# A change to a kernel

A Trainium2 kernel in raw Bass. Each change is traced through the code before it is run; then its result is given, and at the end why.

## The inputs

The reference program's inputs, by name, type and shape:

~~~text
x: float32 [8, 112, 512]
ctx_1024: float32 [8, 375, 256]
L0_attn_wq: float32 [512, 512]
L0_attn_wk: float32 [512, 512]
L0_attn_wv: float32 [512, 512]
L0_attn_wo: float32 [512, 512]
L0_xattn_Wq: float32 [512, 2048]
L0_xattn_Wk: float32 [256, 2048]
L0_xattn_Wv: float32 [256, 2048]
L0_xattn_Wo: float32 [2048, 512]
L0_xattn_gq: float32 [128]
L0_xattn_gk: float32 [128]
L0_ffn_gate_w: float32 [8, 512]
L0_ffn_gate_bias: float32 [8]
L0_ffn_shared_gw: float32 [1408, 512]
L0_ffn_shared_dw: float32 [512, 704]
L0_ffn_up_w: float32 [8, 704, 512]
L0_ffn_down_w: float32 [8, 512, 352]
~~~

## The kernel

This version passes the check below. Parts that the changes do not touch are left out, as marked.

~~~python
from contextlib import ExitStack
import concourse.bass as bass
from concourse import mybir
F32 = mybir.dt.float32
F32R = mybir.dt.float32r
U32 = mybir.dt.uint32
ALU = mybir.AluOpType
ACT = mybir.ActivationFunctionType
AX_X = mybir.AxisListType.X
P = 128
BANK = 512
B, T, D = 8, 112, 512
TOK = B * T
DC = D // P
HALF = B // 2
HT = HALF * T
# ... lines 17 to 19 left out
SA_HEADS, SA_DH, WINDOW = 16, 32, 64
# ... lines 21 to 23 left out
XA_HEADS, XA_DH = 16, 128
KV, CD = 375, 256
CC = CD // P
KT_N = 3
KT = KV // KT_N
KVP = KV + 1
PAIRS = XA_HEADS // 2
PW = 2 * XA_DH
# ... lines 32 to 45 stand in the diff
    eng.wait_ge(sem, i * per + n)
def run_slots(eng, slot, head, lag, groups):
# ... lines 48 to 55 left out
def round_high(pool, hi, raw, zero):
    zeros = zero[0:raw.shape[0], 0:1]
    if len(raw.shape) == 3:
        zeros = zeros.unsqueeze(2)
    return pool.tensor_tensor(hi, raw, zeros.broadcast_to(list(raw.shape)), ALU.add)
def three_products(pe, out, st_hi, st_lo, mv_hi, mv_lo, first, last):
    pe.matmul(out, st_hi, mv_hi, start=first, stop=False)
    pe.matmul(out, st_lo, mv_hi, start=False, stop=False)
    return pe.matmul(out, st_hi, mv_lo, start=False, stop=last)
def layer_norm_stages(env, sem, x, rows, tiles, groups=1):
    st, mv, rstd, half = env["ln_stats"], env["ln_mv"], env["ln_rstd"], env["neg_half"]
    ends = [tiles * (g + 1) // groups for g in range(groups)]
    def stat(dve, t):
        dve.bn_stats(st[0:rows, t, :], x[0:rows, t, :]).then_inc(sem["ln_stat"], 1)
        dve.wait_ge(sem["ln_stat"], t + 1)
        dve.bn_aggr(mv[0:rows, t, :], st[0:rows, t, :]).then_inc(sem["ln_mean"], 1)
    def power(pool, g):
# ... lines 73 to 75 left out
        pool.tensor_scalar(part, mv[0:rows, start:end, 1], LN_EPS, None, ALU.add).then_inc(sem["ln_eps"], 1)
        pool.wait_ge(sem["ln_eps"], g + 1)
        pool.tensor_tensor(part, part, half[0:rows, start:end], ALU.pow).then_inc(sem["ln_pow"], 1)
# ... lines 79 to 83 left out
def turn_stages(nc, env, sem, norm_done, banks):
    resid, hi, lo, ident = env["resid"], env["xT_hi"], env["xT_lo"], env["ident"]
    n = len(banks)
    views = [bank[:, 0:DC * P].rearrange("p (c t) -> p c t", c=DC) for bank in banks]
# ... lines 88 to 94 left out
    def high(act, t):
        act.wait_ge(sem["turned"], t + 1)
        act.copy(hi[:, :, t * P:(t + 1) * P], views[t % n]).then_inc(sem["turn_hi"], 1)
    def low(dve, t):
# ... lines 99 to 109 left out
def land_views(nc):
    def views(user, wanted):
        with ExitStack() as es:
            return {n: es.enter_context(nc.sbuf_tensor(f"{user}_{n}", [P] + shape, dt))[:] for n, shape, dt in wanted}
    v = views("land_xa", [("ctx", [B, 2 * CC, KV], F32R), ("wk_raw", [CC, PW], F32),
                          ("wk_hi", [CC, PW], F32R), ("wk_lo", [CC, PW], F32R), ("wq_raw", [DC, PW], F32),
                          ("wq_hi", [DC, PW], F32R), ("wq_lo", [DC, PW], F32R)])
# ... lines 117 to 124 stand in the diff
    wanted = [("qT_hi", [2, TOK], F32R), ("qT_lo", [2, TOK], F32R), ("q_sq", [2, HT], F32), ("k_sq", [KT_N * PW], F32),
              ("k_hat", [KT_N * PW], F32), ("kT_place", [2 * 2 * KVP], F32), ("nat_raw", [2, KT_N * CD], F32)]
    with ExitStack() as es:
        v = {n: es.enter_context(nc.sbuf_tensor("front_" + n, [P] + shape, dt))[:] for n, shape, dt in wanted}
        for n, shape in (("front_banks", [2, BANK]), ("k01_ps", [BANK])):
            v[n] = es.enter_context(nc.psum_tensor("front_" + n, [P] + shape, F32))[:]
        return v
def expert_views(nc):
    F, E, NB = F32, EXPERTS, SLOT_TILES
    pad = 2 * 2 * TOK + 2 * HT + 2 * 2 * KVP + 2 * KT_N * PW - 2 * HC * TOK - 4 * HT
    front = [("h_hi", [HC, TOK], F32R), ("h_lo", [HC, TOK], F32R), ("silu_g", [2, HT], F), ("h_full", [2, HT], F), ("pad", [pad], F),
# ... lines 136 to 138 left out
    blocks = [("x_nat", [2, D], F), ("xb_hi", [D], F32R), ("xb_lo", [D], F32R),
              ("h_blk", [HPAD], F), ("hT", [2 * P], F), ("h3_hi", [P], F32R), ("h3_lo", [P], F32R), ("logitsT", [TOK], F), ("score", [TILES, E], F), ("chosen", [TILES, E], F),
# ... lines 141 to 143 left out
              ("ends", [E], F), ("starts", [E], F), ("passed", [NB, E], F), ("owner_f", [NB], F), ("owner", [NB], U32),
              ("slots_f", [2 * TILES], F), ("slots", [2 * TILES], U32)]
# ... lines 146 to 152 stand in the diff
                v.setdefault(n, es.enter_context(nc.psum_tensor(f"ex_{raw}_{n}", [P] + shape, F32))[:])
    v["logitsT"] = v["logitsT"][0:2 * E]
    v["gate_hi"], v["gate_lo"] = v["gate_hl"][:, :, 0], v["gate_hl"][:, :, 1]
    return v
def self_attention(nc, env, xT, x, ctxT, wvT, w_quads, w_pairs, ctx_nat, gains):
# ... lines 158 to 162 left out
    with ExitStack() as es:
        def sb(name, shape, dt=F32):
# ... lines 165 to 192 left out
        st, mv, rstd, half = env["ln_stats"], env["ln_mv"], env["ln_rstd"], env["neg_half"]
# ... lines 194 to 203 left out
        PROJ_SLOTS = {0: (4, 7), 1: (7, 10), 2: (10, 15), 3: (15, 16)}
# ... lines 205 to 215 left out
        def copies_in(s):
            first, last = PROJ_SLOTS.get(s - 1, (0, 0))
            late = [last - 1] if last > first else []
            first, last = PROJ_SLOTS.get(s, (0, 0))
# ... lines 220 to 222 left out
        def places(buf, q, b):
# ... lines 224 to 226 left out
            at = b % HALF
# ... lines 228 to 231 left out
        def tile_cols(t):
            at = t * P - (HALF * T if t >= HALF else 0)
# ... lines 234 to 246 left out
        def ctx_part(k):
            half, b = divmod(k, HALF)
            return ctx_raw[:, :, b * KV:(b + 1) * KV], half
        @block.sync
        def _(sp):
# ... lines 252 to 282 left out
        def _(pool):
# ... lines 284 to 339 left out
            for k in (6, 7):
                part, _ = ctx_part(k)
# ... lines 342 to 345 left out
        def _(act):
# ... lines 347 to 450 left out
        def _(dve):
# ... lines 452 to 497 left out
            def context_low(k):
                part, _ = ctx_part(k)
# ... lines 500 to 567 left out
        def _(pe):
# ... lines 569 to 614 left out
            def scores(u):
# ... lines 616 to 619 left out
                for r in range(QUAD):
                    rows = slice(r * SA_DH, (r + 1) * SA_DH)
# ... lines 622 to 663 left out
                               wo_part(qk_lo, q), q == 0, q == QUADS - 1).then_inc(sem["y_ready"], 1)
# ... lines 665 to 676 left out
                pe.matmul(tile_bank(b - 1)[:], oT_lo[:, q, cols], wo_part(qk_hi, q), start=False, stop=False).then_inc(sem["y_ready"], 1)
# ... lines 678 to 749 left out
            for t in range(2):
                cols = slice(t * KT, (t + 1) * KT)
                for c in range(CC):
                    mm = three_products(pe, env["k01_ps"][0:KT, t * PW:(t + 1) * PW], ctx[:, 1, c, cols], ctx[:, 1, CC + c, cols],
# ... lines 754 to 764 stand in the diff
    ctx = env["ctx"]
    norm, ahead = env["cross_norm"], env["ex_first"]
    ln_stat, ln_power, ln_apply = layer_norm_stages(env, norm, resid, P, TILES, groups=TILES)
    with ExitStack() as es:
        def sb(name, shape, dt=F32):
            return es.enter_context(nc.sbuf_tensor("xa_" + name, shape, dt))
        def ps(name, shape):
            return es.enter_context(nc.psum_tensor("xa_" + name, shape, F32))
        v = expert_views(nc)
# ... lines 774 to 783 stand in the diff
        top_w, total, mix, over, run = v["top_w"], v["total"], v["mix"], v["over"], v["run"]
        n_tiles, ends, starts, passed = v["n_tiles"], v["ends"], v["starts"], v["passed"]
        owner_f, owner, slots_f, slots = v["owner_f"], v["owner"], v["slots_f"], v["slots"]
        gu_ps, et_ps, ey_ps = v["gu_ps"], v["et_ps"], v["ey_ps"]
        h3_hi, h3_lo = v["h3_hi"], v["h3_lo"]
        THIRD = slice(UNIT_W - D, UNIT_W)
        rest = HID - 2 * P
        first_down_ps = [ey_ps[:, 0], ey_ps[:, 1], gu_ps[:, 0, 0], gu_ps[:, 0, 1], gu_ps[:, 1, 0], gu_ps[:, 1, 1], ey_ps[:, 0]]
        sb("front", [P, FRONT])
# ... lines 793 to 820 left out
        names = """wv_loaded wo_loaded pads_set wv_hi_done wv_lo_done wo_hi_done wo_lo_done
# ... lines 822 to 824 left out
            y_ready y_added nat_raw_1_loaded nat_hi_done nat_lo_done nat_0_stored nat_1_stored nat_0_loaded nat_1_loaded""".split()
        sem = {n: es.enter_context(nc.semaphore("xa_" + n)) for n in names}
        sem.update(env["xa_first"])
# ... lines 828 to 834 stand in the diff
        names_x += [f"got_{k}" for k in range(2 * TILES)]
        xs = {n: es.enter_context(nc.semaphore("ex_" + n)) for n in names_x + LN_SEMS}
        xs.update(env["ex_first"])
# ... lines 838 to 843 stand in the diff
            return 0 if u == 0 else TILES + u - 1
        SPARE = (LAST_U - 2) % RING
        def got_at(n):
            return got[:, n, :] if n < 6 else raw[SPARE][:, (n - 6) * D:(n - 5) * D]
# ... lines 848 to 851 left out
        def split_hi(pool, i, q, name, raw, hi, done, per, count):
            hold(pool, sem[name + "_loaded"], i, 16, 16 * (q + 1))
            hold(pool, sem[done], i, per, count)
            round_high(pool, hi[:], raw[:], env["zero"]).then_inc(sem[name + "_hi_done"], 1)
        def split_lo(dve, i, q, name, raw, hi, lo):
            hold(dve, sem[name + "_hi_done"], i, 1, q + 1)
            dve.tensor_tensor(lo[:], raw[:], hi[:].bitcast(F32), ALU.subtract).then_inc(sem[name + "_lo_done"], 1)
# ... lines 859 to 879 left out
        def joined_cols(j):
            at = j % HALF * 2 * T
# ... lines 882 to 893 left out
        def first_low(eng, c, done):
            eng.wait_ge(sem["k_ready"], 2 * (N - 2 + c // 2))
            eng.wait_ge(xs["up_hi_done"], c + 1)
# ... lines 897 to 899 left out
        def _(sp):
            loads = ((wk_raw, "wk", slice(4 * PW, 6 * PW)), (wv_raw, "wv", slice(6 * PW, 8 * PW)),
                     (wq_raw, "wq", slice(0, 4 * PW)), (wo_raw, "wo", slice(8 * PW, 12 * PW)))
            def load_raw(u):
                if u >= 2:
                    sp.wait_ge(sem["nat_lo_done"], u - 1)
                sp.dma_start(nat_raw[0:KT, u % 2], ctx_nat[u // 2, :, u % 2, :]).then_inc(sem[f"nat_raw_{u % 2}_loaded"], 16)
            def store_nat(u):
                sp.wait_ge(sem["nat_lo_done"], u + 1)
                sp.dma_start(ctx_split[u // 2, :, :, u % 2, :], nat[0:KT, u % 2].bitcast(F32)).then_inc(sem[f"nat_{u % 2}_stored"], 16)
            def load_nat(b, i, u):
                hold(sp, sem["c_ready"], i, B, u - 1)
                sp.dma_start(nat[0:KT, b % 2].bitcast(F32), ctx_split[b // 2, :, :, b % 2, :]).then_inc(sem[f"nat_{b % 2}_loaded"], 16)
            def load_weights(q, name):
                raw, cols = {name: (raw, cols) for raw, name, cols in loads}[name]
                if not isinstance(q, int) or q > 0:
                    sp.wait_ge(sem[name + "_lo_done"], q)
                sp.dma_start(raw[:, :, :].rearrange("p a n -> p (a n)"), w_pairs[q, :, cols]).then_inc(sem[name + "_loaded"], 16)
            def clear(g):
                sp.dma_start(sorted_x.rearrange("(g j p) n -> g p j n", g=CLEARS, p=P)[g],
                             y_sb[:, 0, :].unsqueeze(1).broadcast_to([P, NB // CLEARS, D])).then_inc(xs["cleared"], 16)
# ... lines 921 to 923 left out
            sp.sem_clear(range(ended[0], ended[-1] + 1))
# ... lines 925 to 936 left out
            sp.dma_start(gate_w, gateT).then_inc(xs["gate_loaded"], 16)
            sp.dma_start(gate_b, gate_bias.partition_broadcast(P)).then_inc(xs["gate_loaded"], 16)
# ... lines 939 to 954 left out
            sp.dma_start(raw[0][:, UP], w_units[UNIT_A, :, UP]).then_inc(xs["up_0_loaded"], 16)
            load_nat(2, 0, N - B + 2)
            sp.wait_ge(sem["k_ready"], 2 * (N - B + 3))
            sp.dma_start(raw[0][:, DOWN], w_units[UNIT_A, :, DOWN]).then_inc(xs["down_0_loaded"], 16)
            for u in range(N - B + 3, N):
                load_nat(u % B, 0, u)
            def load_up(u, unit):
                if u == RING:
                    sp.wait_ge(xs["up_lo_v"], 2)
# ... lines 964 to 980 stand in the diff
                    sp.wait_ge(xs["xb_turned"], j - 1)
                sp.dma_start(x_nat[:, j % 2, :], sorted_x[j * P:(j + 1) * P, :]).then_inc(xs[f"x_{j % 2}_loaded"], 16)
            def store_y(j):
                sp.wait_ge(xs["y_taken"], TILES + j + 1)
                sp.dma_start(sorted_y[j * P:(j + 1) * P, :], y_sb[:, j % 2, :]).then_inc(xs[f"y_{j % 2}_stored"], 16)
            for u in (1, 2):
                unit = unit_of(u)
                load_up(u, unit)
                load_down(u, unit)
# ... lines 990 to 1006 left out
            for t in range(TILES):
                sp.wait_ge(xs["ln_done"], t + 1)
                sp.dma_start(flat[t * P:(t + 1) * P, :], resid[:, t, :]).then_inc(xs["stored"], 16)
            sp.wait_ge(xs["stored"], 16 * TILES)
        @block.gpsimd
        def _(pool):
# ... lines 1013 to 1092 left out
                    query_scale(i, m)
            query_scale(0, 0, HALF)
# ... lines 1095 to 1103 stand in the diff
                ln_apply(pool, t)
            ln_apply(pool, 0)
# ... lines 1106 to 1113 left out
            pool.memset(h_blk[:, HID:HPAD], 0.0).then_inc(xs["consts_set"], 1)
# ... lines 1115 to 1117 left out
            for t in range(TILES):
                for k in range(2):
                    at = k * TILES + t
# ... lines 1121 to 1126 left out
            for n in range(GATHERS):
                t, k = divmod(n, 2)
                at = k * TILES + t
                pool.indirect_dma_start(got_at(n), None, sorted_y,
                                        bass.IndirectOffsetOnAxis(ap=slots[:, at:at + 1], axis=0)).then_inc(xs[f"got_{n}"], 16)
# ... lines 1132 to 1134 left out
        def _(act):
            def queries_out(i, p):
# ... lines 1137 to 1140 left out
                act.activation(q_sq[:, h, :], y_ps[:, 0:HT], ACT.Square).then_inc(sem["q_sq_done"], 1)
            def context_high(u):
# ... lines 1143 to 1145 left out
                act.copy(cT_hi[:, :, :, u % 2 * T:(u % 2 + 1) * T], c_view).then_inc(sem["cT_hi_done"], CC)
            def slot(s, i):
                u = s - 3
                if 0 <= u < N:
# ... lines 1150 to 1153 left out
                    for c in range(CC if u in PAIRED else 0):
                        hold(act, sem["c_ready" if c else "c0_ready"], i, B, u + 1)
                        act.copy(cT_hi[:, c, :, u % 2 * T:(u % 2 + 1) * T], c_pair[c][:, 0]).then_inc(sem["cT_hi_done"], 1)
                        if has_pair(u, c):
                            hold(act, sem["cT_lo_done"], i, B, u)
                            act.copy(c_second[:, c], c_pair[c][:, 1]).then_inc(sem["c_second_done"], 1)
# ... lines 1160 to 1165 left out
                if 0 <= u < N:
                    hold(act, sem["kT_ready"], i, B, u + 1)
                    act.copy(kT_hi[:, :, 0:KV], turn_ps[:, :, 0:KV]).then_inc(sem["kT_hi_done"], 1)
# ... lines 1169 to 1173 left out
                if 0 <= u < B:
                    act.wait_ge(sem[f"nat_raw_{u % 2}_loaded"], 16 * (u // 2 + 1))
# ... lines 1176 to 1178 left out
                    act.copy(nat[0:KT, u % 2, 0], nat_raw[0:KT, u % 2]).then_inc(sem["nat_hi_done"], 1)
                u = s - 2
                if 0 <= u < N:
                    hold(act, sem["probsT_ready"], i, B, u + 1)
                    hold(act, sem["c_ready"], i, B, u)
                    act.copy(probsT_hi[0:KT], turn_ps[0:KT, :, 0:KT_N * T]).then_inc(sem["probsT_hi_done"], 1)
# ... lines 1185 to 1194 left out
                if j is not None:
                    hold(act, sem["o_ready"], i, HALF, j + 1)
                    hold(act, sem["y_ready"], i, TILES, TILES * (j // HALF - 1) + min(2 * (j % HALF) + 2, TILES))
                    act.copy(oT_hi[:, :, joined_cols(j)], o_view).then_inc(sem["oT_hi_done"], 1)
# ... lines 1199 to 1201 left out
                if s in (N - 4, N - 3):
                    act.wait_ge(xs["up_0_loaded"], 16)
                    act.wait_ge(sem["k_ready"], 2 * s)
                    for c in (0, 1) if s == N - 4 else (2, 3):
                        act.copy(up_hi[:, c, :], raw[0][:, c * CHUNK:(c + 1) * CHUNK]).then_inc(xs["up_hi_done"], 1)
            act.wait_ge(sem["gain_ready"], 1)
            run_slots(act, slot, HEAD, 0, PAIRS)
            def up_high(u):
# ... lines 1210 to 1234 stand in the diff
                act.wait_ge(xs["y_ready"], TILES + max(j - 1, 0))
                act.copy(down_hi[0:rest, j % 2 * D:(j % 2 + 1) * D], raw[u % RING][0:rest, THIRD]).then_inc(xs["third_hi_done"], 1)
            def hidden_out(j):
                act.wait_ge(xs["h_turned"], j + 1)
                act.copy(hT[:], et_ps[:, 1, 0:2 * P]).then_inc(xs["hT_done"], 1)
                act.copy(h3_hi[0:rest], et_ps[0:rest, 1, 2 * P:3 * P]).then_inc(xs["h3_hi_done"], 1)
            def block_x(j):
# ... lines 1242 to 1244 left out
                act.copy(xb_hi[:], et_ps[:, 0, :]).then_inc(xs["xb_hi_done"], 1)
            def probs_high(u):
                act.wait_ge(sem["probsT_ready"], u + 1)
                act.wait_ge(sem["c_ready"], u)
                act.copy(probsT_hi[0:KT], turn_ps[0:KT, :, 0:KT_N * T]).then_inc(sem["probsT_hi_done"], 1)
            def output_high(j, view):
                act.wait_ge(sem["o_ready"], j + 1)
                act.copy(oT_hi[:, :, joined_cols(j)], view).then_inc(sem["oT_hi_done"], 1)
# ... lines 1253 to 1255 left out
            act.copy(kT_hi[:, :, 0:KV], turn_ps[:, :, 0:KV]).then_inc(sem["kT_hi_done"], 1)
# ... lines 1257 to 1269 left out
            act.wait_ge(sem["y_ready"], TILES * (PAIRS - 1) + TILES - 2)
# ... lines 1271 to 1275 left out
            for g in range(2):
                act.wait_ge(xs["logitsT_ready"], g + 1)
                act.copy(logitsT[:, g * HT:(g + 1) * HT], et_ps[0:2 * E, g, 0:HT]).then_inc(xs["logitsT_copied"], 1)
# ... lines 1279 to 1288 left out
            for j in range(NB):
# ... lines 1290 to 1292 left out
                act.activation(silu_g[:, n % 2, 0:HID], gu_ps[:, n % 2, 0, 0:HID], ACT.Silu).then_inc(xs["silu_done"], 1)
# ... lines 1294 to 1305 left out
        def _(dve):
# ... lines 1307 to 1313 left out
            def square_sum(i, s, second):
# ... lines 1315 to 1317 left out
                at = KT_N * T if second else KVP
# ... lines 1319 to 1358 left out
                    hold(dve, sem["y_ready"], i, TILES, tiles_by(u))
# ... lines 1360 to 1416 left out
            dve.wait_ge(sem["gain_ready"], 1)
            first_square_sums()
# ... lines 1419 to 1427 stand in the diff
                if j >= 1:
                    dve.wait_ge(xs["up_ready"], UPS + j)
# ... lines 1430 to 1436 stand in the diff
                count[0] += 1
# ... lines 1438 to 1480 left out
            def weigh():
# ... lines 1482 to 1486 left out
                step(dve.reciprocal(total[:, 1, :], total[:, 0, :]))
# ... lines 1488 to 1507 stand in the diff
                dve.wait_ge(xs["y_ready"], n + 1)
                if base == 0:
                    dve.wait_ge(xs[f"scattered_{t}"], 32)
                if base > 0:
                    dve.wait_ge(xs["combined"], 2 * t + 2)
                bank = first_down_ps[t] if base == 0 else ey_ps[:, n % 2, :]
                dve.tensor_tensor(resid[:, t, :], resid[:, t, :], bank, ALU.add).then_inc(xs["y_taken"], 1)
            def take(j):
                n = TILES + j
                dve.wait_ge(xs["y_ready"], n + 1)
# ... lines 1518 to 1521 left out
                dve.tensor_copy(y_sb[:, j % 2, :], ey_ps[:, n % 2, :]).then_inc(xs["y_taken"], 1)
            def third_low(j):
                u = j + 1
                part = down_hi[0:rest, j % 2 * D:(j % 2 + 1) * D]
                dve.wait_ge(xs["third_hi_done"], j + 1)
                dve.tensor_tensor(down_lo[0:rest, j % 2 * D:(j % 2 + 1) * D], raw[u % RING][0:rest, THIRD], part.bitcast(F32),
                                  ALU.subtract).then_inc(xs["third_lo_done"], 1)
            def hidden_third_low(j):
                dve.wait_ge(xs["h3_hi_done"], j + 1)
                dve.tensor_tensor(h3_lo[0:rest], et_ps[0:rest, 1, 2 * P:3 * P], h3_hi[0:rest].bitcast(F32),
                                  ALU.subtract).then_inc(xs["h3_lo_done"], 1)
            def combine(n):
                t, k = divmod(n, 2)
                dve.wait_ge(xs[f"got_{n}"], 16)
                dve.wait_ge(xs["y_taken"], t + 1)
                if k == 1:
                    dve.wait_ge(xs["combined"], n)
                dve.scalar_tensor_tensor(out=resid[:, t, :], in0=got_at(n), scalar=mix[:, k, t:t + 1],
                                         in1=resid[:, t, :], op0=ALU.mult, op1=ALU.add).then_inc(xs["combined"], 1)
# ... lines 1541 to 1548 left out
            def add(t, bank):
                dve.wait_ge(sem["y_ready"], TILES * (PAIRS - 1) + t + 1)
                dve.tensor_tensor(resid[:, t, :], resid[:, t, :], bank[:], ALU.add).then_inc(sem["y_added"], 1)
# ... lines 1552 to 1642 left out
        def _(pe):
# ... lines 1644 to 1659 left out
            def turn_squares(i, s, second):
# ... lines 1661 to 1663 left out
                at, b = KT_N * T if second else KVP, m % 2 * 2 + second
# ... lines 1665 to 1742 left out
            def slot(s, i):
# ... lines 1744 to 1750 left out
                if 0 <= u < N:
# ... lines 1752 to 1757 left out
                    for h in range(2):
                        for t in range(KT_N):
                            at = (2 * t + h) * XA_DH
# ... lines 1761 to 1773 left out
                        mm.then_inc(sem["y_ready"], 1)
# ... lines 1775 to 1844 left out
            def places():
# ... lines 1846 to 1851 left out
                              picked[:, t, :].unsqueeze(1).broadcast_to([P, later, E]), start=False, stop=(t == TILES - 2))
                pe.matmul(et_ps[:, 1, 0:TILES * E], every[:], picked[:].rearrange("p t e -> p (t e)"), start=True,
# ... lines 1854 to 1868 stand in the diff
                mm.then_inc(xs["up_ready"], 1)
            def dense_down(unit, t, base):
                n = base + t
                if t == 0:
                    pe.wait_ge(xs["down_lo_done"], unit + 1)
                    pe.wait_ge(xs["h_lo_done"], unit * UPS + HC)
                if t == HT // P:
                    pe.wait_ge(xs["h_lo_done"], unit * UPS + UPS)
                if base == 0:
                    bank = first_down_ps[t]
                    if t in (2, 4):
                        pe.wait_ge(xs["mul_done"], UPS - 2 + t // 2)
                    if t == TILES - 1:
                        pe.wait_ge(xs["y_taken"], 1)
                else:
# ... lines 1884 to 1893 stand in the diff
                if j >= 1:
                    pe.wait_ge(xs["xb_lo_done"], j)
# ... lines 1896 to 1898 left out
            def block_up(j):
                u, n = j + 1, UPS + j
                pe.wait_ge(xs["mul_done"], n - 1)
                if j < 2:
                    pe.wait_ge(xs["y_taken"], 2 * j + 4)
# ... lines 1904 to 1906 left out
                for d in range(DC):
                    x_hi, x_lo = xb_hi[:, d * P:(d + 1) * P], xb_lo[:, d * P:(d + 1) * P]
                    for half in range(2):
                        w = slice(half * HID, (half + 1) * HID)
                        w_lo = slice(d * CHUNK + half * HID, d * CHUNK + (half + 1) * HID)
# ... lines 1912 to 1914 left out
            def turn_hidden(j):
                pe.wait_ge(xs["mul_done"], UPS + j + 1)
                if j >= 1:
                    pe.wait_ge(xs["hT_done"], j)
                    pe.wait_ge(xs["h3_lo_done"], j)
# ... lines 1920 to 1922 left out
            def block_down(j):
                u, n = j + 1, TILES + j
                pe.wait_ge(xs["hT_done"], j + 1)
                pe.wait_ge(xs[f"down_{u % RING}_loaded"], 16 * (u // RING + 1))
                pe.wait_ge(xs["y_taken"], n - 1)
# ... lines 1928 to 1930 left out
                pe.wait_ge(xs["h3_lo_done"], j + 1)
                pe.wait_ge(xs["third_lo_done"], j + 1)
                third = slice(j % 2 * D, (j % 2 + 1) * D)
                three_products(pe, ey_ps[:, n % 2, :], h3_hi[0:rest], h3_lo[0:rest], down_hi[0:rest, third], down_lo[0:rest, third],
                               False, True).then_inc(xs["y_ready"], 1)
            def output(t, bank):
# ... lines 1937 to 1940 left out
                mm.then_inc(sem["y_ready"], 1)
# ... lines 1942 to 1953 left out
            for h in range(2):
                for t in range(KT_N):
                    at = (2 * t + h) * XA_DH
# ... lines 1957 to 2012 left out
            for j in range(NB):
# ... lines 2014 to 2017 left out
                    dense_down(0, TILES - 1, 0)
# ... lines 2019 to 2026 stand in the diff
            block_down(NB - 1)
            for k in range(1, UPS):
# ... lines 2029 to 2035 stand in the diff
    with ExitStack() as es:
        def sb(name, shape, dt=F32):
            return es.enter_context(nc.sbuf_tensor(name, shape, dt))
        env = {
            "resid": sb("resid", [P, TILES, D]),
            "xT_hi": sb("xT_hi", [P, DC, TOK], F32R),
            "xT_lo": sb("xT_lo", [P, DC, TOK], F32R),
            "ident": sb("ident", [P, P]),
            "neg_half": sb("neg_half", [P, 8]),
            "ones": sb("ones", [P, 2]),
            "zero": sb("zero", [P, 1]),
            "ln_stats": sb("ln_stats", [P, B, 6]),
            "ln_mv": sb("ln_mv", [P, B, 2]),
            "ln_rstd": sb("ln_rstd", [P, B]),
        }
        env["gain_in"], env["gain"] = sb("gain_in", [P, 2]), sb("gain", [P, 1])
        env.update(land_views(nc))
        sb("land", [P, LAND_XA])
        for n in ("k_ss", "k_ms", "k_inv", "sum_eps"):
            env[n] = sb(n, [P, 2 * KT_N])
        env.update(front_views(nc))
# ... lines 2057 to 2063 stand in the diff
    from concourse.bass_utils import run_bass_kernel_spmd
    a = {k: np.asarray(v) for k, v in inputs.items()}
    def chunks(w):
        return w.reshape(w.shape[0] // P, P, w.shape[1]).transpose(1, 0, 2)
# ... lines 2068 to 2070 left out
    for q in range(QUADS):
        rows = slice(q * P, (q + 1) * P)
# ... lines 2073 to 2075 left out
    for q in range(PAIRS):
        cols = slice(q * PW, (q + 1) * PW)
        pairs.append(np.concatenate([chunks(a["L0_xattn_Wq"][:, cols]).reshape(P, -1),
                                     chunks(a["L0_xattn_Wk"][:, cols]).reshape(P, -1),
                                     chunks(a["L0_xattn_Wv"][:, cols]).reshape(P, -1),
                                     chunks(a["L0_xattn_Wo"][cols]).reshape(P, -1)], axis=1))
    shared_gw, shared_dw = a["L0_ffn_shared_gw"], a["L0_ffn_shared_dw"]
    def unit(up, down):
# ... lines 2084 to 2093 stand in the diff
        "ctxT": chunks(ctx.reshape(B * KV, CD).T),
        "ctx_nat": ctx.reshape(B // 2, 2, KT_N, KT, CD).transpose(0, 3, 1, 2, 4).reshape(B // 2, KT, 2, KT_N * CD),
        "wvT": chunks(a["L0_attn_wv"].T),
        "w_quads": np.stack(quads),
        "w_pairs": np.stack(pairs),
        "gains": np.stack([a["L0_xattn_gq"], a["L0_xattn_gk"]], axis=1),
# ... lines 2100 to 2105 stand in the diff
    aps = [nc.dram_tensor(k, v.shape, mybir.dt.from_np(v.dtype), kind="ExternalInput").ap() for k, v in arrays.items()]
    out = nc.dram_tensor("out", (B, T, D), F32, kind="ExternalOutput").ap()
    decoder_layer(nc, *aps, out)
    r = run_bass_kernel_spmd(nc, [arrays], core_ids=[0])
    return r.results[0]["out"]
~~~

## The check

Each version is built for the chip and then run in the instruction-level simulator with its race detector on. The run must end, and the outputs must be finite and agree with the reference within bounds. A version can fail by a data race, a semaphore race, a deadlock, NaN or inf, wrong values, a read of memory that it has not written, or a refusal by the build. The simulator fills memory that was never written with NaN and refuses most reads of bytes that still belong to an earlier tile.

## Change 1, to the kernel above

~~~diff
--- before.py
+++ after.py
@@ -32,14 +32,17 @@
 XA_SCALE = float(XA_DH) ** -0.5
 EXPERTS, HID, SHARED = 8, 352, 704
 UNITS_E = EXPERTS + SHARED // HID
-HID_TILES = [(0, P), (P, P), (2 * P, HID - 2 * P)]
-HC = len(HID_TILES)
+HC = -(-HID // P)
 UPS = 2 * HC
 TILES = TOK // P
 UNIT_W = DC * 2 * HID + HC * D
 CHUNK = 2 * HID
 SLOT_TILES = 2 * TOK // P + EXPERTS - 1
 HPAD = HC * P
+WIDE = 2 * HPAD
+WIDE_W = DC * WIDE + HC * D
+HALF_P = P // 2
+FIRST_HID = SHARED - HPAD
 def hold(eng, sem, i, per, n):
     if isinstance(i, int) and i * per + n <= 0:
         return
@@ -117,8 +120,9 @@
     v.update(views("land_sa", [("pad", [LAND_CTX], F32), ("w_raw", [2, 2, D], F32), ("wv_raw", [DC, D], F32)]))
     v.update(views("land_wv", [("half", [LAND_CTX // 2], F32), ("wv_hi", [DC, D], F32R), ("wv_lo", [DC, D], F32R)]))
     v.update(views("land_low", [("low_0", [UNIT_W], F32R)]))
-    v.update(views("land_ex", [("raw_0", [UNIT_W], F32), ("up_hi", [DC, CHUNK], F32R), ("up_lo", [DC, CHUNK], F32R),
+    v.update(views("land_ex", [("raw_0", [UNIT_W], F32), ("up_wide", [DC, WIDE], F32R), ("up_lo", [DC, CHUNK], F32R),
                                ("down_hi", [HC * D], F32R), ("down_lo", [HC * D], F32R), ("got", [6, D], F32)]))
+    v["up_hi"] = v["up_wide"][:, :, 0:CHUNK]
     return v
 FRONT = 2 * 2 * TOK + 2 * HT + 2 * KT_N * PW
 def front_views(nc):
@@ -146,7 +150,7 @@
     v = {}
     for raw, dt in (("raw", F32), ("low", F32R)):
         with ExitStack() as es:
-            for n, shape, kind in front + [(raw, [2, UNIT_W], dt)] + blocks:
+            for n, shape, kind in front + [(raw, [2, WIDE_W], dt)] + blocks:
                 part = es.enter_context(nc.sbuf_tensor(f"ex_{raw}_{n}", [P] + shape, kind))[:]
                 v.setdefault(n, part)
             for n, shape in (("gu_ps", [2, 2, BANK]), ("et_ps", [2, BANK]), ("ey_ps", [2, BANK])):
@@ -754,11 +758,11 @@
                                         env["wk_hi"][:, c, :], env["wk_lo"][:, c, :], c == 0, c == CC - 1)
             mm.then_inc(first["k_ready"], 1)
     return sorted(handle.num for handle in sem.values())
-def cross_and_experts(nc, env, w_pairs, ctx_nat, ctx_split, gateT, gate_bias, w_units, sorted_x, sorted_y, out, ended):
+def cross_and_experts(nc, env, w_pairs, ctx_nat, ctx_split, gateT, gate_bias, w_units, w_last, sorted_x, sorted_y, out, ended):
     LAG, HEAD = 5, B + 4
     N = PAIRS * B
     E, NB = EXPERTS, SLOT_TILES
-    UNIT_A, UNIT_B = EXPERTS, EXPERTS + 1
+    UNIT_A = EXPERTS
     LAST_U = NB + 1
     RING = 3
     resid, xT_hi, xT_lo, ident = env["resid"], env["xT_hi"], env["xT_lo"], env["ident"]
@@ -774,10 +778,11 @@
         h_hi, h_lo, silu_g, h_full, y_sb = v["h_hi"], v["h_lo"], v["silu_g"], v["h_full"], v["y_sb"]
         gate_w, gate_b, gate_hi, gate_lo, gate_hl = (v[n] for n in "gate_w gate_b gate_hi gate_lo gate_hl".split())
         before, every, iota_e, level, upto, iota_j = (v[n] for n in "before every iota_e level upto iota_j".split())
+        assert LAST_U % 2 == 0 and LAST_U % RING == 1
         raw = [env["raw_0"], v["raw"][:, 0], v["raw"][:, 1]]
         low = [env["low_0"], v["low"][:, 0], v["low"][:, 1]]
         up_hi, up_lo, down_hi, down_lo, got = (env[n] for n in "up_hi up_lo down_hi down_lo got".split())
-        high = [up_hi, up_lo]
+        high, up_wide = [up_hi, up_lo], env["up_wide"]
         x_nat, xb_hi, xb_lo, h_blk, hT, logitsT = v["x_nat"], v["xb_hi"], v["xb_lo"], v["h_blk"], v["hT"], v["logitsT"]
         score, chosen, onehot, weighed = v["score"], v["chosen"], v["onehot"], v["weighed"]
         picked, slot_of, top_v, top_i, top_f = v["picked"], v["slot_of"], v["top_v"], v["top_i"], v["top_f"]
@@ -828,7 +833,7 @@
         names_x = """gate_loaded consts_set more_consts gate_hi_done gate_lo_done logitsT_ready logitsT_copied logits_ready logits_added
             logits_exp router places_ready owner_ready slots_ready cleared xb_turned xb_hi_done xb_lo_done
             up_ready silu_done mul_done h_hi_done h_lo_done h_turned
-            hT_done h3_hi_done h3_lo_done third_hi_done third_lo_done y_ready y_taken y_stored combined stored""".split()
+            hT_done h3_hi_done h3_lo_done third_hi_done third_lo_done last_up_loaded y_ready y_taken y_stored combined stored""".split()
         names_x += [f"{part}_{k}_loaded" for part in ("up", "down") for k in range(1, RING)]
         names_x += [f"x_{k}_loaded" for k in range(2)] + [f"y_{k}_stored" for k in range(2)]
         names_x += [f"scattered_{t}" for t in range(TILES)]
@@ -838,6 +843,14 @@
         out_stat, out_power, out_apply = layer_norm_stages(env, xs, resid, P, TILES, groups=TILES)
         GATHERS = 2 * TILES
         UP, DOWN = slice(0, DC * CHUNK), slice(DC * CHUNK, UNIT_W)
+        UP_LAST, DOWN_LAST = slice(0, DC * WIDE), slice(DC * WIDE, WIDE_W)
+        def rows_of(unit, c):
+            return slice(HALF_P, P) if (unit, c) == (0, HC - 1) else slice(0, P)
+        def up_cols(u, c):
+            n = WIDE if u == LAST_U else CHUNK
+            return slice(c * n, (c + 1) * n)
+        def high_of(u, c):
+            return up_wide[:, c, :] if u == LAST_U else high[u % 2][:, c, :]
         def ups_before(u):
             return 0 if u == 0 else min(UPS + u - 1, UPS + NB)
         def downs_before(u):
@@ -964,17 +977,25 @@
                     sp.wait_ge(xs["up_lo_g"], 2)
                 if u > RING:
                     sp.wait_ge(xs["up_ready"], ups_before(u - RING + 1))
-                sp.dma_start(raw[u % RING][:, UP], w_units[unit, :, UP]).then_inc(xs[f"up_{u % RING}_loaded"], 16)
+                if u == LAST_U:
+                    sp.dma_start(raw[u % RING][:, UP], w_last[:, UP]).then_inc(xs[f"up_{u % RING}_loaded"], 16)
+                else:
+                    sp.dma_start(raw[u % RING][:, UP], w_units[unit, :, UP]).then_inc(xs[f"up_{u % RING}_loaded"], 16)
             def load_down(u, unit):
                 if u == RING:
                     sp.wait_ge(xs["down_lo_done"], 1)
                 if u > RING:
                     sp.wait_ge(xs["y_ready"], downs_before(u - RING + 1))
-                sp.dma_start(raw[u % RING][:, DOWN], w_units[unit, :, DOWN]).then_inc(xs[f"down_{u % RING}_loaded"], 16)
+                if u == LAST_U:
+                    sp.dma_start(raw[u % RING][:, UP.stop:UP_LAST.stop], w_last[:, UP.stop:UP_LAST.stop]).then_inc(
+                        xs["last_up_loaded"], 16)
+                    sp.dma_start(raw[u % RING][:, DOWN_LAST], w_last[:, DOWN_LAST]).then_inc(xs[f"down_{u % RING}_loaded"], 16)
+                else:
+                    sp.dma_start(raw[u % RING][:, DOWN], w_units[unit, :, DOWN]).then_inc(xs[f"down_{u % RING}_loaded"], 16)
             sp.wait_ge(xs["owner_ready"], 1)
             def unit_of(u):
                 if u == LAST_U:
-                    return UNIT_B
+                    return None
                 return sp.value_load(owner[0:1, u - 1:u], min_val=0, max_val=EXPERTS - 1)
             def load_x(j):
                 if j >= 2:
@@ -1095,9 +1116,9 @@
             run_slots(pool, slot, HEAD, 0, PAIRS)
             def up_low(u):
                 for c in (2, 3):
-                    cols = slice(c * CHUNK, (c + 1) * CHUNK)
+                    cols = up_cols(u, c)
                     pool.wait_ge(xs["up_hi_done"], DC * u + c + 1)
-                    pool.tensor_tensor(low[u % RING][:, cols], raw[u % RING][:, cols], high[u % 2][:, c, :].bitcast(F32),
+                    pool.tensor_tensor(low[u % RING][:, cols], raw[u % RING][:, cols], high_of(u, c).bitcast(F32),
                                        ALU.subtract).then_inc(xs["up_lo_g"], 1)
             def normalise(t):
                 ln_power(pool, t)
@@ -1210,25 +1231,27 @@
                 act.wait_ge(xs[f"up_{u % RING}_loaded"], 16 * (u // RING + 1))
                 act.wait_ge(xs["up_ready"], ups_before(max(u - 1, 1)))
                 for c in range(DC):
-                    act.copy(high[u % 2][:, c, :], raw[u % RING][:, c * CHUNK:(c + 1) * CHUNK]).then_inc(xs["up_hi_done"], 1)
+                    if u == LAST_U and c == DC - 1:
+                        act.wait_ge(xs["last_up_loaded"], 16)
+                    act.copy(high_of(u, c), raw[u % RING][:, up_cols(u, c)]).then_inc(xs["up_hi_done"], 1)
             def down_high(unit, u):
                 act.wait_ge(xs[f"down_{u % RING}_loaded"], 16 * (u // RING + 1))
                 if unit == 1:
                     act.wait_ge(xs["y_ready"], TILES + NB)
-                act.copy(down_hi, raw[u % RING][:, DOWN]).then_inc(xs["down_hi_done"], 1)
+                act.copy(down_hi, raw[u % RING][:, DOWN_LAST if u == LAST_U else DOWN]).then_inc(xs["down_hi_done"], 1)
             def silu(k, base):
-                m = HID_TILES[k % HC][1]
+                rows = rows_of(min(base, 1), k % HC)
                 act.wait_ge(xs["up_ready"], base + k + 1)
                 if base + k >= 2:
                     act.wait_ge(xs["mul_done"], base + k - 1)
-                act.activation(silu_g[0:m, (base + k) % 2, :], gu_ps[0:m, (base + k) % 2, 0, 0:HT], ACT.Silu).then_inc(xs["silu_done"], 1)
+                act.activation(silu_g[rows, (base + k) % 2, :], gu_ps[0:P - rows.start, (base + k) % 2, 0, 0:HT], ACT.Silu).then_inc(xs["silu_done"], 1)
             def hidden_high(unit, k):
                 g, c = divmod(k, HC)
-                m = HID_TILES[c][1]
+                rows = rows_of(unit, c)
                 act.wait_ge(xs["mul_done"], k + 1 if unit == 0 else UPS + NB + k + 1)
                 if unit == 1 and k == 0:
                     act.wait_ge(xs["y_ready"], TILES)
-                act.copy(h_hi[0:m, c, g * HT:(g + 1) * HT], h_full[0:m, k % 2, :]).then_inc(xs["h_hi_done"], 1)
+                act.copy(h_hi[rows, c, g * HT:(g + 1) * HT], h_full[rows, k % 2, :]).then_inc(xs["h_hi_done"], 1)
             def third_high(j):
                 u = j + 1
                 act.wait_ge(xs[f"down_{u % RING}_loaded"], 16 * (u // RING + 1))
@@ -1419,9 +1442,9 @@
             run_slots(dve, slot, HEAD, 0, PAIRS)
             def up_low(u, *chunks):
                 for c in chunks or (0, 1):
-                    cols = slice(c * CHUNK, (c + 1) * CHUNK)
+                    cols = up_cols(u, c)
                     dve.wait_ge(xs["up_hi_done"], DC * u + c + 1)
-                    dve.tensor_tensor(low[u % RING][:, cols], raw[u % RING][:, cols], high[u % 2][:, c, :].bitcast(F32),
+                    dve.tensor_tensor(low[u % RING][:, cols], raw[u % RING][:, cols], high_of(u, c).bitcast(F32),
                                       ALU.subtract).then_inc(xs["up_lo_v"], 1)
             def block_low(j):
                 dve.wait_ge(xs["xb_hi_done"], j + 1)
@@ -1430,7 +1453,7 @@
                 dve.tensor_tensor(xb_lo[:], et_ps[:, 0, :], xb_hi[:].bitcast(F32), ALU.subtract).then_inc(xs["xb_lo_done"], 1)
             def down_low(unit, u):
                 dve.wait_ge(xs["down_hi_done"], unit + 1)
-                dve.tensor_tensor(down_lo, raw[u % RING][:, DOWN], down_hi.bitcast(F32),
+                dve.tensor_tensor(down_lo, raw[u % RING][:, DOWN_LAST if u == LAST_U else DOWN], down_hi.bitcast(F32),
                                   ALU.subtract).then_inc(xs["down_lo_done"], 1)
             count = [0]
             def step(ins):
@@ -1488,20 +1511,19 @@
                 for k in range(2):
                     step(dve.tensor_tensor(mix[:, k, :], top_w[:, k, :], total[:, 1, :], ALU.mult))
             def gated(k, base):
-                m = HID_TILES[k % HC][1]
+                rows = rows_of(min(base, 1), k % HC)
                 n = base + k
                 dve.wait_ge(xs["silu_done"], n + 1)
                 shared = k if base == 0 else UPS + k
                 if shared >= 2:
                     dve.wait_ge(xs["h_lo_done"], shared - 1)
-                dve.tensor_tensor(h_full[0:m, k % 2, :], silu_g[0:m, n % 2, :], gu_ps[0:m, n % 2, 1, 0:HT],
+                dve.tensor_tensor(h_full[rows, k % 2, :], silu_g[rows, n % 2, :], gu_ps[rows, n % 2, int(rows.start == 0), 0:HT],
                                   ALU.mult).then_inc(xs["mul_done"], 1)
             def hidden_low(unit, k):
                 g, c = divmod(k, HC)
-                m = HID_TILES[c][1]
-                cols = slice(g * HT, (g + 1) * HT)
+                rows, cols = rows_of(unit, c), slice(g * HT, (g + 1) * HT)
                 dve.wait_ge(xs["h_hi_done"], unit * UPS + k + 1)
-                dve.tensor_tensor(h_lo[0:m, c, cols], h_full[0:m, k % 2, :], h_hi[0:m, c, cols].bitcast(F32),
+                dve.tensor_tensor(h_lo[rows, c, cols], h_full[rows, k % 2, :], h_hi[rows, c, cols].bitcast(F32),
                                   ALU.subtract).then_inc(xs["h_lo_done"], 1)
             def add_shared(t, base):
                 n = base + t
@@ -1854,15 +1876,14 @@
                           stop=True).then_inc(xs["places_ready"], 1)
             def dense_up(k, base, w_hi, w_lo, between=None):
                 g, c = divmod(k, HC)
-                at, m = HID_TILES[c]
                 n = base + k
                 if n >= 2:
                     pe.wait_ge(xs["mul_done"], n - 1)
                 cols = slice(g * HT, (g + 1) * HT)
-                for half in range(2):
-                    w = slice(half * HID + at, half * HID + at + m)
+                for half in range(1 if (base, c) == (0, HC - 1) else 2):
+                    w = slice((2 * c + half) * P, (2 * c + half + 1) * P)
                     for d in range(DC):
-                        mm = three_products(pe, gu_ps[0:m, n % 2, half, 0:HT], w_hi[:, d, w], w_lo[:, d, w],
+                        mm = three_products(pe, gu_ps[:, n % 2, half, 0:HT], w_hi[:, d, w], w_lo[:, d, w],
                                             xT_hi[:, d, cols], xT_lo[:, d, cols], d == 0, d == DC - 1)
                         if between is not None and (half, d) == (1, 1):
                             between()
@@ -1884,10 +1905,10 @@
                     bank = ey_ps[:, n % 2, :]
                     pe.wait_ge(xs["y_taken"], n - 1)
                 cols = slice(t * P, (t + 1) * P)
-                for c, (_, m) in enumerate(HID_TILES):
-                    w = slice(c * D, (c + 1) * D)
-                    mm = three_products(pe, bank, h_hi[0:m, c, cols], h_lo[0:m, c, cols],
-                                        down_hi[0:m, w], down_lo[0:m, w], c == 0, c == HC - 1)
+                for c in range(HC):
+                    w, rows = slice(c * D, (c + 1) * D), rows_of(unit, c)
+                    mm = three_products(pe, bank, h_hi[rows, c, cols], h_lo[rows, c, cols], down_hi[rows, w], down_lo[rows, w],
+                                        c == 0, c == HC - 1)
                 mm.then_inc(xs["y_ready"], 1)
             def turn_block(j):
                 pe.wait_ge(xs[f"x_{j % 2}_loaded"], 16 * (j // 2 + 1))
@@ -2019,8 +2040,8 @@
                 else:
                     block_down(j - 1)
                 turn_hidden(j)
-            last_hi = high[LAST_U % 2]
-            last_lo = low[LAST_U % RING][:, UP].rearrange("p (a n) -> p a n", a=DC)
+            last_hi = up_wide
+            last_lo = low[LAST_U % RING][:, UP_LAST].rearrange("p (a n) -> p a n", a=DC)
             pe.wait_ge(xs["up_lo_v"], 2 * (LAST_U + 1))
             pe.wait_ge(xs["up_lo_g"], 2 * (LAST_U + 1))
             dense_up(0, UPS + NB, last_hi, last_lo)
@@ -2029,7 +2050,7 @@
                 dense_up(k, UPS + NB, last_hi, last_lo)
             for t in range(TILES):
                 dense_down(1, t, TILES + NB)
-def decoder_layer(nc, xT, x, ctxT, ctx_nat, wvT, w_quads, w_pairs, gains, gateT, gate_bias, w_units, out):
+def decoder_layer(nc, xT, x, ctxT, ctx_nat, wvT, w_quads, w_pairs, gains, gateT, gate_bias, w_units, w_last, out):
     sorted_x = nc.dram_tensor("sorted_x", (SLOT_TILES * P, D), F32, kind="Internal").ap()
     sorted_y = nc.dram_tensor("sorted_y", (SLOT_TILES * P, D), F32, kind="Internal").ap()
     ctx_split = nc.dram_tensor("ctx_split", (B // 2, KT, 2, 2, KT_N * CD), F32, kind="Internal").ap()
@@ -2057,7 +2078,7 @@
         for group, wanted in (("cross_norm", LN_SEMS + TURN_SEMS), ("xa_first", XA_FIRST_SEMS), ("ex_first", EX_FIRST_SEMS)):
             env[group] = {n: es.enter_context(nc.semaphore(f"{group}_{n}")) for n in wanted}
         ended = self_attention(nc, env, xT, x, ctxT, wvT, w_quads, w_pairs, ctx_nat, gains)
-        cross_and_experts(nc, env, w_pairs, ctx_nat, ctx_split, gateT, gate_bias, w_units, sorted_x, sorted_y, out, ended)
+        cross_and_experts(nc, env, w_pairs, ctx_nat, ctx_split, gateT, gate_bias, w_units, w_last, sorted_x, sorted_y, out, ended)
 def kernel(**inputs):
     import numpy as np
     import concourse.bacc as bacc
@@ -2084,10 +2105,15 @@
         tail = np.zeros((HC * P - HID, D), down.dtype)
         return np.concatenate([chunks(up).reshape(P, -1), chunks(np.concatenate([down, tail], axis=0)).reshape(P, -1)], axis=1)
     units = [unit(a["L0_ffn_up_w"][e].T, a["L0_ffn_down_w"][e].T) for e in range(EXPERTS)]
-    for s in range(SHARED // HID):
-        rows = slice(s * HID, (s + 1) * HID)
-        gu = np.concatenate([shared_gw[SHARED:][rows], shared_gw[:SHARED][rows]], axis=0)
-        units.append(unit(gu.T, shared_dw.T[rows]))
+    gate_up = np.stack([shared_gw[SHARED:].T, shared_gw[:SHARED].T], axis=1)
+    def interleaved(rows):
+        return np.concatenate([gate_up[:, :, c:min(c + P, rows.stop)].reshape(D, -1) for c in range(rows.start, rows.stop, P)], axis=1)
+    whole, half = FIRST_HID // P * P, FIRST_HID % P
+    up = np.concatenate([interleaved(slice(0, FIRST_HID)), np.zeros((D, CHUNK - 2 * FIRST_HID), shared_gw.dtype)], axis=1)
+    down = np.concatenate([shared_dw.T[:whole], np.zeros((P - half, D), shared_dw.dtype), shared_dw.T[whole:FIRST_HID]], axis=0)
+    units.append(np.concatenate([chunks(up).reshape(P, -1), chunks(down).reshape(P, -1)], axis=1))
+    last = np.concatenate([chunks(interleaved(slice(FIRST_HID, SHARED))).reshape(P, -1),
+                           chunks(shared_dw.T[FIRST_HID:]).reshape(P, -1)], axis=1)
     arrays = {
         "xT": chunks(x.reshape(TOK, D).T),
         "x_rows": x.reshape(TILES, P, D).transpose(1, 0, 2),
@@ -2100,6 +2126,7 @@
         "gateT": chunks(a["L0_ffn_gate_w"].T),
         "gate_bias": a["L0_ffn_gate_bias"],
         "w_units": np.stack(units),
+        "w_last": last,
     }
     arrays = {"in_" + k: np.ascontiguousarray(v) for k, v in arrays.items()}
     nc = bacc.Bacc("TRN2", target_bir_lowering=False, num_devices=1)
~~~

### Trace

1. Hunks in order.
 - Constants: `HID_TILES` goes; HC stays 3 and HPAD 384; WIDE=768, WIDE_W=4*768+1536=4608, HALF_P=64, FIRST_HID=320 come in.
 - `land_views`: `up_hi` becomes a strided view of `up_wide` [4,768].
 - `expert_views`: ring slots 1 and 2 grow from 4352 to 4608 words.
 - Signatures, the `UNIT_B` removal, an assert, the name `up_wide`, the semaphore `last_up_loaded`, helpers `rows_of`, `up_cols`, `high_of`.
 - SP `load_up` and `load_down`: the last unit comes from `w_last` in three DMAs.
 - Pool, ACT and DVE: `up_low`, `up_high`, `down_high`, `down_low`, `silu`, `hidden_high`, `gated`, `hidden_low` take new slices.
 - PE: `dense_up`, `dense_down`, `last_hi`, `last_lo`.
 - Host: interleaved gate/up columns and the new array `w_last`.

2. Host layout. `gate_up` is [D,2,704], gate first. `interleaved(slice(0,320))` yields 256+256+128=640 columns; the zero block adds 704-640=64, so the width is 704. Down has 256 rows, 64 zero rows, then rows 256 to 319: 384 rows. The unit is 2816+1536=4352 wide, so `np.stack` accepts it. `last`: 320, 448 and 576 each give 256 columns, 768 in all; down rows 320 to 703 are 384. Width 4608 equals WIDE_W. The dict order ends `w_units`, `w_last`, and both signatures have the two in that order. Every shared column appears once.

3. First shared unit on PE. k=0: c=0, slices 0:128 and 128:256, gate and up. k=2: c=2, only half 0, slice 512:640, so 64 gate columns land on partitions 0-63 and 64 up columns on 64-127 of bank `gu_ps[:,0,0]`. k=5 is the same on `gu_ps[:,1,0]`. `silu` reads `gu_ps[0:64]` and writes `silu_g[64:128]`. `gated` takes `silu_g[64:128]` and `gu_ps[64:128, n % 2, 0]`, since `int(rows.start == 0)` is 0. Gate and up of one hidden unit meet on one partition. Only one tensor input of that DVE operation is in PSUM.

4. Is an ACT output at partition 64 from an input at 0 legal? Both starts are quadrant multiples and 64 partitions fit above 64. The Trainium skill gives each operand its own start address and one common channel count, which allows it. Closed on that reading.

5. Does `dense_down` read unwritten rows? For unit 0, c=2 it reads h_hi, h_lo, down_hi and down_lo at 64:128; `hidden_high` and `hidden_low` wrote exactly rows 64:128, and down is copied whole. Those down rows are shared rows 256-319. For unit 1 all 128 rows are written by `dense_up` with M=128, then silu, gated, high and low. Base is 27, so `min(base, 1)` is 1 and the rows are full. Closed.

6. The K=64 matmul starts at row 64 and accumulates into a bank used by K=128 matmuls. Could distinct row tiles collide? The Trainium skill's tensor-engine page allows row starts 0/32/64/96, and its PSUM page reports collisions between different row tiles of one tiling mode. Here the 128-row tile contains the 64-row tile, so these are not two disjoint row tiles of one mode running together, and matmuls complete in order. The three small products share one tile. No fault follows.

7. Bank reuse. silu n, then gated n (`silu_done` n+1), then PE n+2 (`mul_done` n+1). `first_down_ps[2]` waits `mul_done` 5 and `[4]` waits 6, which cover the last readers n=4 and n=5. The unused half-1 bank at c=2 has no reader. Closed.

8. Landing offsets in words. raw_0 0-4352; up_wide 4352-7424; up_lo 7424-10240; down_hi -11776; down_lo -13312; got -16384. `land_xa` totals 12000+1536+3072=16608, so the new layout ends lower. The early writes overlie ctx, 1500 words a batch. up_hi chunks 0,1 now span 4352-5056 and 5120-5824: batches 2 and 3, and `k_ready` 2*(N-4) covers batch 3. Chunks 2,3 end at 7360, batch 4, covered by 2*(N-3).

9. `first_low` waits 2*(N-2+c//2). Its destination is in left-out lines; taken as `up_lo`, c=0,1 end at 8832 (batch 5) and c=2,3 end at 10240, below 10500 (batch 6). The waits cover both. down_hi moves from batches 6,7 to batches 6,7. down_lo and got still overlay the same wk and wq buffers.

10. Last unit. NB=21, LAST_U=22; 22%3=1 and 22%2=0, so the assert holds and raw[1] (4608 wide) and up_wide are the buffers. `load_up` fills 0-2816 after `up_ready` 25, unit 19's block. `load_down` fills 2816-3072 and 3072-4608 after unit 19's down product, whose PE code waited `third_lo_done`; old down data at 2816-4352 is thus free.

11. Does ACT read too soon? Chunks 0 to 2 end at 2304, within the `up_1_loaded` portion; units 1,4,...,22 make 8 loads, 128, equal to 16*(22//3+1). Chunk 3 is 2304-3072 and waits `last_up_loaded` 16, which one DMA supplies. The DVE and Pool lows wait `up_hi_done`, so they inherit that order. `down_high` waits `down_1_loaded` 128 and reads 3072:4608.

12. Could the new ACT wait form a cycle? It needs the block 18 down product. `up_high(22)` already needs `up_ready` 26, that is, block_up(19); block_down(18) comes later on PE and needs hidden_out(18) and third_high(18). Whether ACT issues those before `up_high(22)` stands in left-out lines of its loop. block_up(20) needs only `up_high(21)`, so the ordinary two-ahead order closes it. No printed line shows a cycle.

13. Overwrite of up_wide: `up_high(22)` waits for unit 20's up products, the last user of high[0]; unit 21 sits in `up_lo`. Gap columns 704:768 are first written here and read only by `last_hi`. `up_low` works chunk for chunk in place over raw[1], with matching columns. got in raw[2] spans 8*512=4096, inside the slot.

14. `between` fires at (half,d)==(1,1), which c=2 of the first unit no longer reaches. The calls that pass it are left out; nothing printed places one at k=2 or 5. Likewise `blocks` shift by 512 words over buffers whose allocation lines are left out, and the space total cannot be formed; growth is 2048 bytes.

15. Weighing: arithmetic, partitions and loads agree. The riskiest new access is chunk 3 of the last unit, spanning two DMAs, closed by `act.wait_ge(xs["last_up_loaded"], 16)`. Residual risk lies in the hidden `between` call, the ACT order and the shifted blocks. The forecast is a pass.

Verdict before the run: it passes the check (chance of passing: 75 in 100).

### Result

The version passed the check.

## Why change 1 passed

A near version failed with a semaphore race:

~~~text
SemaphoreRace: Activation (I-5166) waits for semaphore $180 ex_up_1_loaded >= 128, which can be met by SP (I-3460) (incremented it to 128) and also by SP (I-3481) (incremented it to 144): on hardware the wait may pass after either.
~~~

From that version to this one:

~~~diff
--- before.py
+++ after.py
@@ -834,5 +834,5 @@
             logits_exp router places_ready owner_ready slots_ready cleared xb_turned xb_hi_done xb_lo_done
             up_ready silu_done mul_done h_hi_done h_lo_done h_turned
-            hT_done h3_hi_done h3_lo_done third_hi_done third_lo_done y_ready y_taken y_stored combined stored""".split()
+            hT_done h3_hi_done h3_lo_done third_hi_done third_lo_done last_up_loaded y_ready y_taken y_stored combined stored""".split()
         names_x += [f"{part}_{k}_loaded" for part in ("up", "down") for k in range(1, RING)]
         names_x += [f"x_{k}_loaded" for k in range(2)] + [f"y_{k}_stored" for k in range(2)]
@@ -989,5 +989,5 @@
                 if u == LAST_U:
                     sp.dma_start(raw[u % RING][:, UP.stop:UP_LAST.stop], w_last[:, UP.stop:UP_LAST.stop]).then_inc(
-                        xs[f"up_{u % RING}_loaded"], 16)
+                        xs["last_up_loaded"], 16)
                     sp.dma_start(raw[u % RING][:, DOWN_LAST], w_last[:, DOWN_LAST]).then_inc(xs[f"down_{u % RING}_loaded"], 16)
                 else:
@@ -1233,5 +1233,5 @@
                 for c in range(DC):
                     if u == LAST_U and c == DC - 1:
-                        act.wait_ge(xs[f"up_{u % RING}_loaded"], 16 * (u // RING + 2))
+                        act.wait_ge(xs["last_up_loaded"], 16)
                     act.copy(high_of(u, c), raw[u % RING][:, up_cols(u, c)]).then_inc(xs["up_hi_done"], 1)
             def down_high(unit, u):
~~~

The place most easily broken is the last unit's up weights, `LAST_U` = 22 in `raw[1]`. They arrive by two DMAs: columns 0:2816 from `load_up` and 2816:3072 from `load_down`. No printed SP line waits for the first to land before the second is issued.

The near version put both on `xs[f"up_{u % RING}_loaded"]`. ACT's first wait, `16 * (u // RING + 1)` = 128, concerns the first DMA, and the pass to chunk 3 asked for 144. The message names that pair: the wait for `ex_up_1_loaded >= 128` can be met by SP's increment to 128 or by SP's increment to 144.

The Trainium skill's DMA page gives the chip side: a DMA raises its semaphore in shares from up to 16 engines, so with two in flight a threshold can be filled partly by the later one while earlier data is missing. ACT could then copy chunks 0 to 2 too soon.

In the passing version the second DMA increments `xs["last_up_loaded"]`, and ACT waits for 16 there only before chunk 3 (2304:3072). `up_1_loaded` ends at 128, from units 1, 4, ..., 22, eight loads. Each wait has one source. The rule comes from the message and the skill page.

The trace in hindsight. Step 11 decided it: eight loads make 128, and `last_up_loaded` 16 is supplied by one DMA.

Step 12 is false in "block_up(20) needs only `up_high(21)`": the printed code also has `pe.wait_ge(xs["mul_done"], n - 1)`, here 25, and more lines are left out. Step 13 is false in "read only by `last_hi`": both `up_low` functions also read columns 704:768 through `high_of`, after `up_hi_done`.

Steps 9, 12 and 14 leaned on left-out lines: the target of `first_low`, ACT's order, the `between` calls, the shifted blocks and the space. The pass settles these for the build and the simulator, and step 4's partition-shifted ACT write for the build. The chip was not run.

To carry over. When a load is split into two DMAs that may be in flight together and a consumer waits for the first part alone, check that each part has its own semaphore; a lower threshold on a shared one can be met by the later part.
